# A change to a kernel

A Trainium2 kernel in raw Bass. Each change is traced through the code before it is run; then its result is given, and at the end why.

## The inputs

From the reference program:

~~~python
kernel_name = 'mk_conv_preact_d2_conv_nhwc256_r4_a4f553'
~~~

The reference program's inputs, by name, type and shape:

~~~text
x: float32 [8, 32, 32, 64]
L0_conv_wg: float32 [3, 3, 64]
L0_conv_wg1: float32 [3, 3, 64]
L0_conv_g_gamma: float32 [64]
L0_conv_g_beta: float32 [64]
L0_conv_g_mean: float32 [64]
L0_conv_g_var: float32 [64]
L0_conv_g1_gamma: float32 [64]
L0_conv_g1_beta: float32 [64]
L0_conv_g1_mean: float32 [64]
L0_conv_g1_var: float32 [64]
L0_conv_out_gamma: float32 [64]
L0_conv_out_beta: float32 [64]
L0_conv_out_mean: float32 [64]
L0_conv_out_var: float32 [64]
L1_conv_W: float32 [3, 3, 64, 64]
L1_conv_b: float32 [64]
~~~

## The kernel

This version passes the check below. Parts that the changes do not touch are left out, as marked.

~~~python
from contextlib import ExitStack
from concourse import mybir
B, H, W, C = 8, 32, 32, 64
TILES = 2
BT = B // TILES
N = W * C
HALF = N // 2
BANK = 512
CP = 4
CG = C // CP
PITCH = C + 2
ROWS = W + 2
STEPS = 5
DT = 0.2
BN_EPS, GN1_EPS, GN2_EPS = 1e-3, 1e-5, 1e-5
GROUPS = 32
PER_GROUP = H * W * (C // GROUPS)
PAIRS = W // 2
HP = H + 2
NCOEF = 7
# ... lines 21 to 44 stand in the diff
    ALU, ACT, AX = mybir.AluOpType, mybir.ActivationFunctionType, mybir.AxisListType
    jobs = job_table()
    job_no = {name: i for i, (name, _) in enumerate(jobs)}
# ... lines 48 to 52 left out
    with ExitStack() as ctx:
        def sb(name, shape, dt=f32):
            return ctx.enter_context(nc.sbuf_tensor(name, shape, dt))
        def sem(name):
            return ctx.enter_context(nc.semaphore(name))
        coef = sb("coef", [128, TILES, NCOEF, N])
        state = sb("state", [128, TILES, 2, ROWS, PITCH])
        ring = sb("ring", [128, RING, N])
        hi = sb("hi", [128, (PAIRS + 1) * BT * HP], f32r)
        lo = sb("lo", [128, (PAIRS + 1) * BT * HP], f32r)
        sobel_m = sb("sobel_m", [128, 4, 128], f32r)
# ... lines 64 to 66 left out
        smooth = sb("smooth", [128, CP, 32])
        diff = sb("diff", [128, CP, 32])
# ... lines 69 to 72 left out
        ones = sb("ones", [128, 128])
# ... lines 74 to 77 left out
        bn4o = sb("bn4o", [CP, 2, 2 * CG])
        bnp = sb("bnp", [128, 2, 2, CG])
        outp = sb("outp", [128, 5])
        outw = sb("outw", [128, 4])
        gsum = sb("gsum", [128, TILES, 4, GROUPS])
        rs_in = sb("rs_in", [128, GROUPS])
# ... lines 84 to 86 left out
        wred = sb("wred", [128, 8])
        stats = sb("stats", [128, BT, 6])
        mv = sb("mv", [128, TILES, BT, 2])
        minus16 = sb("minus16", [128, 1])
        gn2 = sb("gn2", [128, TILES, 6, BT])
# ... lines 92 to 99 stand in the diff
        wtern = coef[:, 1, 6, 18 * C:27 * C]
        sT = [state[:, t, 1, :, :].rearrange("p r q -> p (r q)")[:, 0:N] for t in range(TILES)]
        gT = [ring[:, 0, :], ring[:, 1, :]]
        gN = [coef[:, t, 6, :] for t in range(TILES)]
        g1N = sT
        def h_at(t, k, dw=0, dc=0, w0=0, w1=W):
            return state[:, t, k % 2, 1 + dw + w0:1 + dw + w1, 1 + dc:1 + dc + C]
        def wc(ap):
            return ap.rearrange("p (w c) -> p w c", c=C)
        def half(ap, h):
            return ap[:, h * HALF:(h + 1) * HALF]
        def slot_ap(name):
            return psum[:, slot_of[name], :]
        taps_in, bn_in, outp_in, wl_in = sem("taps_in"), sem("bn_in"), sem("outp_in"), sem("wl_in")
        x_loaded = [sem("x_loaded0"), sem("x_loaded1")]
        x_again = [sem("x_again0"), sem("x_again1")]
        out_stored = sem("out_stored")
        pe_job = sem("pe_job")
        slot_free = [sem(f"slot_free{q}") for q in range(SLOTS)]
        pool_step, dve_step, act_step = sem("pool_step"), sem("dve_step"), sem("act_step")
# ... lines 120 to 125 stand in the diff
        s_ready, s_hi, s_lo, s_halo = sem("s_ready"), sem("s_hi"), sem("s_lo"), sem("s_halo")
        s_reordered, den_const = sem("s_reordered"), sem("den_const")
        rs_asked, rs_given = sem("rs_asked"), sem("rs_given")
        bn4_ready, outw_ready = sem("bn4_ready"), sem("outw_ready")
        sobel_m_ready, dense_m_ready = sem("sobel_m_ready"), sem("dense_m_ready")
        c14_ready, u_ready, y_ready, sb_ready, d_ready, coef_ready = (sem(n) for n in (
            "c14_ready", "u_ready", "y_ready", "sb_ready", "d_ready", "coef_ready"))
        product, ring_free = sem("product"), sem("ring_free")
        halo_ready, s_scaled = sem("halo_ready"), sem("s_scaled")
        wabs_ready, kept_ready, alpha_ready, tern_ready = (sem(n) for n in (
            "wabs_ready", "kept_ready", "alpha_ready", "tern_ready"))
        mv_ready, q_ready, norm_ready, xn_ready, xh_ready, xl_ready = (sem(n) for n in (
            "mv_ready", "q_ready", "norm_ready", "xn_ready", "xh_ready", "xl_ready"))
        pads_ready, odd_ready, sum_ready = sem("pads_ready"), sem("odd_ready"), sem("sum_ready")
        def wait_job(eng, name):
            eng.wait_ge(pe_job, job_no[name] + 1)
        def wait_reader(eng, name):
            eng.wait_ge(slot_free[slot_of[name]], uses_before[name] + 1)
        def frees(ins, name):
            ins.then_inc(slot_free[slot_of[name]], 1)
# ... lines 146 to 162 stand in the diff
            for i, col in enumerate(out_cols):
                for k in range(2):
                    sp.dma_start(outp[64 * k:64 * k + 64, i:i + 1], col).then_inc(outp_in, 16)
            for t in range(TILES):
                sp.wait_ge(product, products_through(STEPS - 1, t) - products_of(STEPS - 1) + 1)
                sp.dma_start(coef[:, t, 1, :], x_nat[t]).then_inc(x_again[t], 16)
            for t in range(TILES):
                for h in range(2):
                    wait_reader(sp, f"tb_{t}_{h}")
                    sp.dma_start(half(out_nat[t], h), half(coef[:, t, 4, :], h)).then_inc(out_stored, 16)
            sp.wait_ge(out_stored, 16 * 2 * TILES)
        @blk.gpsimd
        def _(pool):
            steps = [0]
            def then(ins):
                steps[0] += 1
                ins.then_inc(pool_step, 1)
                pool.wait_ge(pool_step, steps[0])
# ... lines 181 to 185 left out
            nc.gpsimd.memset(minus16[:, :], -(2 * DT) ** 2).then_inc(den_const, 1)
            then(nc.gpsimd.memset(spread4[:, :, :], 0.0))
            select(spread4[:, :, :], [[-1, CP], [0, 32]], 0, 1, 1.0).then_inc(spread_ready, 1)
            then(nc.gpsimd.memset(block[:, :, :], 1.0))
            then(select(block[:, :, :], [[-32, CP], [0, 32]], 0, 1, 0.0, ALU.is_ge))
            then(select(block[:, :, :], [[32, CP], [0, 32]], 31, -1, 0.0, ALU.is_ge))
            then(nc.gpsimd.memset(near[:, :, :, :], 0.0))
# ... lines 193 to 199 stand in the diff
            then(select(smooth[:, :, :], [[-32, CP], [-1, 32]], 0, 1, 2.0))
            then(select(smooth[:, :, :], [[-32, CP], [-1, 32]], -1, 1, 1.0))
            then(select(smooth[:, :, :], [[-32, CP], [-1, 32]], 1, 1, 1.0))
            then(times_block(smooth[:, :, :]))
            then(select(smooth[:, :, :], [[-32, CP], [FAR, 32]], -1, 1, 2.0))
            select(smooth[:, :, :], [[-32, CP], [FAR, 32]], -30 - 31 * FAR, 1, 2.0).then_inc(sobel_src, 1)
            then(nc.gpsimd.memset(diff[:, :, :], 0.0))
            then(select(diff[:, :, :], [[-32, CP], [-1, 32]], -1, 1, 1.0))
            then(select(diff[:, :, :], [[-32, CP], [-1, 32]], 1, 1, -1.0))
            then(times_block(diff[:, :, :]))
# ... lines 210 to 215 stand in the diff
                part = pairavg[64 * k:64 * k + 64, :, :, :]
                then(select(part, [[0, 2], [-2, GROUPS], [0, 2]], 0, 1, 0.0, ALU.is_ge))
                select(part, [[0, 2], [2, GROUPS], [0, 2]], 1, -1, 0.0, ALU.is_ge).then_inc(pairavg_ready, 1)
                pool.wait_ge(pairavg_ready, k + 1)
            wait_job(pool, "gx_1_1")
            nc.gpsimd.memset(hi[:, :].bitcast(f32), 0.0).then_inc(pads_ready, 1)
            nc.gpsimd.memset(lo[:, :].bitcast(f32), 0.0).then_inc(pads_ready, 1)
        @blk.scalar
        def _(act):
            steps, asked = [0], [0]
            def then(ins):
                steps[0] += 1
                ins.then_inc(act_step, 1)
                act.wait_ge(act_step, steps[0])
            def copy(dst, src, func=ACT.Copy, **kw):
                return nc.scalar.activation(dst, src, func, **kw)
            def rsqrt_first(p, n):
                asked[0] += 1
                act.wait_ge(rs_asked, asked[0])
                then(copy(rs_ln[0:p, 0:n], rs_in[0:p, 0:n], ACT.Ln))
                copy(rs_y[0:p, 0:n], rs_ln[0:p, 0:n], ACT.Exp, scale=-0.5).then_inc(rs_given, 1)
            def square_of(t):
                act.wait_ge(xm_ready, t + 1)
                copy(wc(square), h_at(t, 0), ACT.Square).then_inc(sq_ready, 1)
            def wrap(t, k, done):
                s = state[:, t, k % 2, :, :]
                copy(s[:, 0, 1:1 + C], s[:, W, 1:1 + C]).then_inc(done, 1)
                copy(s[:, W + 1, 1:1 + C], s[:, 1, 1:1 + C]).then_inc(done, 1)
                copy(s[:, 1:1 + W, 0:1], s[:, 1:1 + W, C:C + 1]).then_inc(done, 1)
# ... lines 245 to 252 stand in the diff
                copy(sT[t].rearrange("p (g a w) -> p g a w", a=CP, w=W),
                     h_at(t, 0).rearrange("p w (a g) -> p g a w", g=CG)).then_inc(s_reordered, 1)
            def to_depthwise(t, h):
                wait_job(act, f"t2_{t}_1")
                frees(copy(half(sT[t], h), slot_ap(f"t2_{t}_{h}")), f"t2_{t}_{h}")
            def sobel_square(t, g, h):
                name = f"{('gy', 'gx')[g]}_{t}_{h}"
                wait_job(act, name)
                frees(copy(half(coef[:, t, g, :], h), slot_ap(name), ACT.Square, scale=0.5), name)
            def bn_relu(t, conv, h):
# ... lines 263 to 266 left out
                for j in range(CG // 2):
                    cg = h * (CG // 2) + j
                    ins = copy(gT[conv][:, cg * 128:cg * 128 + 128], slot_ap(name)[:, j * 128:j * 128 + 128],
# ... lines 270 to 277 left out
            def c14(t):
                wait_reader(act, f"gx_{t}_0")
                wait_reader(act, f"gx_{t}_1")
                copy(coef[:, t, 2, :], coef[:, t, 1, :], bias=1.0 + 2.0 * DT).then_inc(c14_ready, 1)
            def reciprocal_first(t):
                act.wait_ge(u_ready, t + 1)
                act.wait_ge(den_const, 1)
                then(copy(coef[:, t, 2, :], coef[:, t, 3, :], ACT.Ln, bias=minus16[:, 0:1]))
                copy(coef[:, t, 4, :], coef[:, t, 2, :], ACT.Exp, scale=-1.0).then_inc(y_ready, 1)
                act.wait_ge(y_ready, 2 * t + 1)
                copy(coef[:, t, 5, :], coef[:, t, 4, :], scale=-2.0 * DT).then_inc(y_ready, 1)
            def d_of(t):
                act.wait_ge(sb_ready, t + 1)
                copy(coef[:, t, 0, :], coef[:, t, 2, :], scale=-1.0, bias=1.0).then_inc(d_ready, 1)
                copy(coef[:, t, A0, :], coef[:, t, 2, :], scale=-2.0, bias=1.0).then_inc(d_ready, 1)
            nc.scalar.preload_act_table_set("natural_log_exp_and_others")
            for i, row in enumerate(bn_rows):
# ... lines 295 to 371 stand in the diff
                           bias=outw[:, 3:4]), f"th_{t}_{h}")
            def normalise(t):
                act.wait_ge(norm_ready, t + 1)
# ... lines 375 to 381 left out
            def to_odd_pairs(t):
# ... lines 383 to 386 left out
                for dst, src in ((hi, coef[:, t, 5, :]), (lo, coef[:, t, 6, :])):
# ... lines 388 to 391 left out
                    copy(d[0:64, BT:, 1:1 + H], s[64:128, :, :]).then_inc(odd_ready, 1)
                    copy(d[64:128, 0:PAIRS * BT, 1:1 + H], s[0:64, :, :]).then_inc(odd_ready, 1)
            def relu_dense(t, h):
                act.wait_ge(alpha_ready, 1)
                wait_job(act, f"cf_{t}_{h}")
                frees(copy(half(coef[:, t, 0, :], h), slot_ap(f"cf_{t}_{h}"), ACT.Relu, scale=wred[:, 7:8],
                           bias=outp[:, 4:5]), f"cf_{t}_{h}")
# ... lines 399 to 431 stand in the diff
            V = nc.vector
            def then(ins):
                steps[0] += 1
                ins.then_inc(dve_step, 1)
                dve.wait_ge(dve_step, steps[0])
            def signal(ins, done, value):
                ins.then_inc(done, 1)
                dve.wait_ge(done, value)
            def stt(out_ap, in0, scalar, in1, op0, op1):
                return V.scalar_tensor_tensor(out=out_ap, in0=in0, scalar=scalar, in1=in1, op0=op0, op1=op1)
            def leave(name):
                frees(V.memset(wred[:, 6:7], 0.0), name)
            def rsqrt(p, n, dst, ask):
# ... lines 445 to 456 left out
            def sum_x(t):
                dve.wait_ge(x_loaded[t], 16)
                V.tensor_reduce(gsum[:, t, 0, :], x_in[t].rearrange("p (w g c) -> p g w c", g=GROUPS, c=2),
                                AX.XY, ALU.add).then_inc(xsum_ready, 1)
            def centre(t):
                wait_job(dve, f"mean_{t}")
                ins = V.tensor_scalar(gsum[:, t, 1, :], slot_ap(f"mean_{t}")[:, 0:GROUPS], 1.0 / PER_GROUP, None,
# ... lines 464 to 468 left out
            def sum_squares(t):
                dve.wait_ge(sq_ready, t + 1)
                signal(V.tensor_reduce(gsum[:, t, 2, :], square.rearrange("p (w g c) -> p g w c", g=GROUPS, c=2),
                                       AX.XY, ALU.add), vsum_ready, t + 1)
            def scale_s(t):
                wait_job(dve, f"var_{t}")
                ask = V.tensor_scalar(rs_in[:, :], slot_ap(f"var_{t}")[:, 0:GROUPS], 1.0 / PER_GROUP, GN1_EPS,
                                      ALU.mult, ALU.add)
                rsqrt(128, GROUPS, gsum[:, t, 3, :], ask)
                s = grouped(h_at(t, 0))
                leave(f"var_{t}")
# ... lines 480 to 489 stand in the diff
            m4 = compact.rearrange("p (k g) w -> p k g w", g=CG)
            tv = taps[:, :].rearrange("p (k x g) -> p k x g", x=3, g=CG)
            def tap(d):
# ... lines 493 to 503 stand in the diff
                  V.tensor_scalar(rs_in[0:CP, 0:2 * CG], bn4[:, 3, :], BN_EPS, None, ALU.add))
            then(V.tensor_tensor(bn4w[:, 1, :], bn4w[:, 0, :], gamma, ALU.mult))
# ... lines 506 to 538 stand in the diff
                then(stt(c[3], c[2], -2.0, c[5], ALU.add, ALU.mult))
# ... lines 540 to 580 stand in the diff
                if n in sum_ends:
                    k, t = sum_ends[n]
                    wait_job(dve, f"acc_{k}_{t}_1")
                else:
# ... lines 585 to 590 stand in the diff
                signal(V.tensor_tensor(wc(ring[:, slot, :]), wc(coef[:, t, a, :]), h_at(t, k, dw, dc), ALU.mult),
                       product, made[0])
            def rest(t, k):
                old = h_at(t, k + 1)
                if k == 1:
                    dve.wait_ge(s_scaled, t + 1)
# ... lines 597 to 600 left out
            def total(t, k):
# ... lines 602 to 629 left out
            def second_norm(t):
# ... lines 631 to 636 left out
            def lower_half(t):
                dve.wait_ge(xh_ready, t + 1)
                signal(V.tensor_tensor(coef[:, t, 6, :], coef[:, t, 3, :], coef[:, t, 5, :], ALU.subtract),
                       xl_ready, t + 1)
            def output_sum(t):
                for h in range(2):
# ... lines 643 to 672 stand in the diff
            mm = nc.tensor.matmul
            def take(name):
# ... lines 675 to 677 left out
            def small(name, n, lhsT, rhs):
                mm(take(name)[:, 0:n], lhsT, rhs, start=True, stop=True).then_inc(pe_job, 1)
            def turns(name, blocks):
                dst = take(name)
                for j, src in enumerate(blocks):
                    ins = nc.tensor.transpose(dst[:, j * 128:j * 128 + 128], src, ident[:, :])
                ins.then_inc(pe_job, 1)
            def to_depthwise(t, h):
                pe.wait_ge(s_reordered, t + 1)
                turns(f"t2_{t}_{h}", [half(sT[t], h)[:, j * 128:j * 128 + 128] for j in range(CG // 2)])
            def sobel(t, g, h):
# ... lines 689 to 713 left out
            def depthwise(t, conv, h):
# ... lines 715 to 719 left out
                for j in range(CG // 2):
# ... lines 721 to 723 left out
                    for dy, o, i in ((1, slice(0, H), slice(0, H)), (0, slice(1, H), slice(0, H - 1)),
                                     (2, slice(0, H - 1), slice(1, H))):
                        ins = mm(to[:, :, o], taps_m[:, 48 * conv + 16 * dy + cg, :], src[:, :, i],
                                 start=(dy == 1), stop=(dy == 2))
                ins.then_inc(pe_job, 1)
            def back(t, conv, h):
                wait_reader(pe, f"cv_{t}_{conv}_{h}")
# ... lines 731 to 737 stand in the diff
                    pe.wait_ge(product, summed[0] + 1)
                    src = ring[:, summed[0] % RING, :]
                    summed[0] += 1
                    for q in range(4):
                        ins = mm(dst[q // 2][:, (q % 2) * BANK:(q % 2 + 1) * BANK], ident[:, :],
                                 src[:, q * BANK:(q + 1) * BANK], start=(i == 0), stop=(i == count - 1))
                        if i == count - 1 and q == 1:
# ... lines 745 to 750 stand in the diff
            def h_paired(t):
                for h in range(2):
                    wait_reader(pe, f"acc_{STEPS - 1}_{t}_{h}")
                    paired(t, "th", wc(coef[:, t, 3, :]), h)
            def x_paired(t):
                pe.wait_ge(x_again[t], 16)
                for h in range(2):
                    paired(t, "tx", wc(coef[:, t, 1, :]), h)
            def group_mean2(t):
                pe.wait_ge(mv_ready, t + 1)
                small(f"mean2_{t}", BT, pairavg[:, :, :, :].rearrange("p a b c -> p (a b c)"), mv[:, t, :, 0])
# ... lines 762 to 770 stand in the diff
                        to = dst[:, bank * BANK:(bank + 1) * BANK].rearrange("p (r h) -> p r h", h=H)
                        steps = [(b, dy, part) for b in range(2) for dy in range(3) for part in (hi, lo)]
                        for i, (b, dy, part) in enumerate(steps):
                            rows = part[:, :].rearrange("p (r h) -> p r h", h=HP)
                            ins = mm(to, dense_m[:, b, dy, :], rows[:, (j0 + b) * BT:(j0 + b + 4) * BT, dy:dy + H],
                                     start=(i == 0), stop=(i == len(steps) - 1))
                    ins.then_inc(pe_job, 1)
# ... lines 778 to 782 left out
            spreadm = spread4[:, :, :].rearrange("p a b -> p (a b)")
            pe.wait_ge(spread_ready, 1)
            pe.wait_ge(taps_in, 32)
            small("wtaps", 2 * 9 * CG, spreadm, taps4[:, :, :, :].rearrange("p a k g -> p (a k g)"))
# ... lines 787 to 794 stand in the diff
            small("mean_1", GROUPS, blockm, gsum[:, 1, 0, :])
            pe.wait_ge(ident_ready, 1)
            to_depthwise(0, 0)
            to_depthwise(0, 1)
            pe.wait_ge(sobel_m_ready, 4)
# ... lines 800 to 812 stand in the diff
            back(0, 0, 1)
            to_depthwise(1, 0)
            to_depthwise(1, 1)
            back(0, 1, 0)
            back(0, 1, 1)
            pe.wait_ge(kept_ready, 1)
# ... lines 819 to 851 stand in the diff
          "L0_conv_g_mean", "L0_conv_g1_mean", "L0_conv_g_var", "L0_conv_g1_var", "L0_conv_out_gamma",
          "L0_conv_out_beta", "L0_conv_out_mean", "L0_conv_out_var", "L1_conv_b", "L1_conv_W"]
# ... lines 854 to 870 left out
~~~

## The check

Each version is built for the chip and then run in the instruction-level simulator with its race detector on. The run must end, and the outputs must be finite and agree with the reference within bounds. A version can fail by a data race, a semaphore race, a deadlock, NaN or inf, wrong values, a read of memory that it has not written, or a refusal by the build. The simulator fills memory that was never written with NaN and refuses most reads of bytes that still belong to an earlier tile.

## Change 1, to the kernel above

~~~diff
--- before.py
+++ after.py
@@ -21,24 +21,26 @@
 A0, AE, FS, AXM, AXP, AYM, AYP = 1, 3, 0, 6, 4, 2, 5
 RING = 3
 SLOTS = 4
+ORDER = [(0, 0), (1, 0), (0, 1), (2, 0), (1, 1), (3, 0), (2, 1), (4, 0), (3, 1), (4, 1)]
 FAR = 200
 def job_table():
-    early = ["wtaps", "mean_0", "bnrow", "var_0", "mean_1", "t2_0_0", "t2_0_1",
-             "gy_0_0", "gy_0_1", "gx_0_0", "gx_0_1", "wsum", "var_1",
-             "cv_0_0_0", "cv_0_0_1", "cv_0_1_0", "bk_0_0_0", "cv_0_1_1", "bk_0_0_1", "t2_1_0", "t2_1_1",
+    early = ["wtaps", "mean_0", "var_0", "mean_1", "t2_0_0", "t2_0_1",
+             "gy_0_0", "gy_0_1", "gx_0_0", "gx_0_1", "bnrow", "var_1",
+             "cv_0_0_0", "cv_0_0_1", "wsum", "cv_0_1_0", "bk_0_0_0", "cv_0_1_1", "bk_0_0_1", "t2_1_0", "t2_1_1",
              "bk_0_1_0", "bk_0_1_1", "alpha",
-             "cv_1_0_0", "cv_1_0_1", "cv_1_1_0", "bk_1_0_0", "cv_1_1_1", "bk_1_0_1", "bk_1_1_0",
-             "gy_1_0", "gy_1_1", "bk_1_1_1", "gx_1_0", "gx_1_1"]
+             "cv_1_0_0", "cv_1_0_1", "gy_1_0", "gy_1_1", "gx_1_0", "gx_1_1",
+             "cv_1_1_0", "bk_1_0_0", "cv_1_1_1", "bk_1_0_1", "bk_1_1_0", "bk_1_1_1"]
     jobs = [(name, i % SLOTS) for i, name in enumerate(early)]
     def halves(name, t):
         return [(f"{name}_{t}_{h}", 2 * t + h) for h in range(2)]
-    for k in range(STEPS):
-        for t in range(TILES):
-            if (k, t) == (STEPS - 1, 1):
-                jobs += halves("th", 0) + halves("tx", 0)
-            jobs += [(f"acc_{k}_{t}_{h}", 2 * t + h) for h in range(2)]
-    jobs += [("mean2_0", 0)] + halves("th", 1) + halves("tx", 1) + [("var2_0", 1), ("mean2_1", 2)]
-    jobs += halves("cf", 0) + [("var2_1", 3)] + halves("tb", 0) + halves("cf", 1) + halves("tb", 1)
+    for k, t in ORDER:
+        if (k, t) == (STEPS - 2, 1):
+            jobs += halves("th", 0) + halves("tx", 0)
+        if (k, t) == (STEPS - 1, 1):
+            jobs += [("mean2_0", 0), ("var2_0", 1)]
+        jobs += [(f"acc_{k}_{t}_{h}", 2 * t + h) for h in range(2)]
+    jobs += [("cf_0_0", 0)] + halves("th", 1) + halves("tx", 1) + [("cf_0_1", 1)]
+    jobs += [("mean2_1", 2), ("var2_1", 3)] + halves("tb", 0) + halves("cf", 1) + halves("tb", 1)
     return jobs
 def network(nc, x, wg, wg1, bn_rows, out_cols, conv_w, out):
     f32, f32r, i32 = mybir.dt.float32, mybir.dt.float32r, mybir.dt.int32
@@ -92,8 +94,7 @@
         psum = ctx.enter_context(nc.psum_tensor("psum", [128, SLOTS, HALF], f32))
         x_in = [ring[:, t, :] for t in range(TILES)]
         square = ring[:, 2, :]
-        scratch = ring[:, 2, :]
-        compact = coef[:, 0, 0:2, :].rearrange("p a n -> p (a n)")[:, 0:96 * 32].rearrange("p (m w) -> p m w", w=32)
+        compact = coef[:, 0, 5:7, :].rearrange("p a n -> p (a n)")[:, 0:96 * 32].rearrange("p (m w) -> p m w", w=32)
         taps_m = coef[:, 1, 0:6, :].rearrange("p a n -> p (a n)").rearrange("p (m n) -> p m n", n=128)
         wl = coef[:, 1, 6, 0:9 * C]
         wabs = coef[:, 1, 6, 9 * C:18 * C]
@@ -120,6 +121,7 @@
         spread_ready, near_ready, ident_ready, sobel_src = (sem(n) for n in (
             "spread_ready", "near_ready", "ident_ready", "sobel_src"))
         ones_ready, pairavg_ready, zero_ready = sem("ones_ready"), sem("pairavg_ready"), sem("zero_ready")
+        first_zeros = sem("first_zeros")
         compact_ready, taps_m_ready = sem("compact_ready"), sem("taps_m_ready")
         xsum_ready, xm_ready, sq_ready, vsum_ready = (sem(n) for n in (
             "xsum_ready", "xm_ready", "sq_ready", "vsum_ready"))
@@ -146,17 +148,19 @@
         def products_of(k):
             return 4 if k == 0 else 5
         def products_through(k, t):
-            return TILES * sum(products_of(kk) for kk in range(k)) + products_of(k) * (t + 1)
+            return sum(products_of(kk) for kk, _ in ORDER[:ORDER.index((k, t)) + 1])
+        def states_through(k, t):
+            return sum(kk < STEPS - 1 for kk, _ in ORDER[:ORDER.index((k, t)) + 1])
         x_nat = x.rearrange("(t b) h w c -> t (b h) (w c)", t=TILES)
         out_nat = out.rearrange("(t b) h w c -> t (b h) (w c)", t=TILES)
         blk = ctx.enter_context(nc.Block())
         @blk.sync
         def _(sp):
+            sp.dma_start(x_in[0], x_nat[0]).then_inc(x_loaded[0], 16)
             for conv, src in enumerate((wg, wg1)):
                 sp.dma_start(taps4[:, conv, :, :],
                              src.rearrange("y x (a g) -> a (y x) g", g=CG)).then_inc(taps_in, 16)
-            for t in range(TILES):
-                sp.dma_start(x_in[t], x_nat[t]).then_inc(x_loaded[t], 16)
+            sp.dma_start(x_in[1], x_nat[1]).then_inc(x_loaded[1], 16)
             for k in range(2):
                 sp.dma_start(wl[64 * k:64 * k + 64, :].rearrange("i (k o) -> i k o", o=C),
                              conv_w.rearrange("y x i o -> i (y x) o")).then_inc(wl_in, 16)
@@ -193,7 +197,6 @@
             for d in range(3):
                 then(select(near[:, d, :, :], [[-32, CP], [-1, 32]], 1 - d, 1, 1.0))
                 times_block(near[:, d, :, :]).then_inc(near_ready, 1)
-            nc.gpsimd.memset(coef[:, 1, 0:6, :].rearrange("p a n -> p (a n)"), 0.0).then_inc(zero_ready, 1)
             then(nc.gpsimd.memset(ident[:, :], 0.0))
             select(ident[:, :], [[-1, 128]], 0, 1, 1.0).then_inc(ident_ready, 1)
             then(nc.gpsimd.memset(smooth[:, :, :], 0.0))
@@ -210,6 +213,7 @@
             then(select(diff[:, :, :], [[0, CP], [1, 32]], 0, 0, 0.0, ALU.is_gt))
             select(diff[:, :, :], [[0, CP], [-1, 32]], 31, 0, 0.0, ALU.is_gt).then_inc(sobel_src, 1)
             nc.gpsimd.memset(ones[:, :], 1.0).then_inc(ones_ready, 1)
+            nc.gpsimd.memset(coef[:, 1, 3:6, :].rearrange("p a n -> p (a n)"), 0.0).then_inc(zero_ready, 1)
             nc.gpsimd.memset(dense_m[:, :, :, :].bitcast(f32), 0.0).then_inc(zero_ready, 1)
             then(nc.gpsimd.memset(pairavg[:, :, :, :], 0.25))
             for k in range(2):
@@ -245,8 +249,7 @@
                 copy(s[:, 1:1 + W, C + 1:C + 2], s[:, 1:1 + W, 1:2]).then_inc(done, 1)
             def split_hi(t):
                 act.wait_ge(s_ready, t + 1)
-                if t:
-                    wait_job(act, "gx_0_1")
+                wait_job(act, "gx_0_1")
                 copy(wc(hi[:, 0:N]), h_at(t, 0)).then_inc(s_hi, 1)
             def reorder(t):
                 act.wait_ge(s_ready, t + 1)
@@ -295,77 +298,76 @@
                 act.dma_start(bn4[:, i // 2, (i % 2) * CG:(i % 2 + 1) * CG], row).then_inc(bn_in, 16)
             wait_job(act, "wtaps")
             frees(copy(taps[:, :], slot_ap("wtaps")[:, 0:2 * 9 * CG]), "wtaps")
+            square_of(0)
+            act.wait_ge(sobel_src, 2)
+            for i, (m, scale) in enumerate(((smooth, 1.0), (smooth, -1.0), (diff, 1.0), (diff, 2.0))):
+                copy(sobel_m[:, i, :], m[:, :, :].rearrange("p a b -> p (a b)"), scale=scale)\
+                    .then_inc(sobel_m_ready, 1)
+            rsqrt_first(128, GROUPS)
+            reorder(0)
+            to_depthwise(0, 0)
+            to_depthwise(0, 1)
+            square_of(1)
             rsqrt_first(CP, 2 * CG)
-            square_of(0)
-            act.wait_ge(compact_ready, 1)
-            act.wait_ge(zero_ready, 1)
-            for conv in range(2):
+            def expand(conv):
+                act.wait_ge(compact_ready, 1)
+                act.wait_ge((first_zeros, zero_ready)[conv], 1)
                 for q in range(CP):
                     p = slice(32 * q, 32 * q + 32)
                     m = slice(48 * conv, 48 * conv + 48)
                     copy(taps_m[p, m, 32 * q:32 * q + 32], compact[p, m, :]).then_inc(taps_m_ready, 1)
-                if conv == 0:
-                    rsqrt_first(128, GROUPS)
-                    wait_job(act, "bnrow")
-                    frees(copy(bnp[:, :, :, :].rearrange("p a b c -> p (a b c)"), slot_ap("bnrow")[:, 0:4 * CG]),
-                          "bnrow")
-            act.wait_ge(sobel_src, 2)
-            for i, (m, scale) in enumerate(((smooth, 1.0), (smooth, -1.0), (diff, 1.0), (diff, 2.0))):
-                copy(sobel_m[:, i, :], m[:, :, :].rearrange("p a b -> p (a b)"), scale=scale)\
-                    .then_inc(sobel_m_ready, 1)
-            reorder(0)
-            split_hi(0)
-            wrap(0, 0, s_halo)
-            to_depthwise(0, 0)
-            to_depthwise(0, 1)
+            expand(0)
+            sobel_square(0, 0, 0)
+            sobel_square(0, 0, 1)
+            rsqrt_first(128, GROUPS)
+            rsqrt_first(128, 1)
+            sobel_square(0, 1, 0)
+            sobel_square(0, 1, 1)
+            c14(0)
+            wait_job(act, "bnrow")
+            frees(copy(bnp[:, :, :, :].rearrange("p a b c -> p (a b c)"), slot_ap("bnrow")[:, 0:4 * CG]), "bnrow")
+            wait_reader(act, "bnrow")
+            expand(1)
+            act.wait_ge(taps_m_ready, 2 * CP)
+            reciprocal_first(0)
+            split_hi(1)
+            bn_relu(0, 0, 0)
+            bn_relu(0, 0, 1)
+            reorder(1)
             act.wait_ge(wl_in, 32)
             copy(wabs, wl, ACT.Abs, accum_out=wred[:, 0:1]).then_inc(wabs_ready, 1)
-            act.wait_ge(vsum_ready, 1)
-            square_of(1)
-            for g in range(2):
-                for h in range(2):
-                    sobel_square(0, g, h)
-            rsqrt_first(128, GROUPS)
-            c14(0)
-            wait_reader(act, "bnrow")
-            bn_relu(0, 0, 0)
-            reorder(1)
-            split_hi(1)
-            reciprocal_first(0)
-            bn_relu(0, 0, 1)
+            wrap(0, 0, s_halo)
             bn_relu(0, 1, 0)
             to_natural(0, 0, 0)
             bn_relu(0, 1, 1)
             to_natural(0, 0, 1)
+            d_of(0)
             to_depthwise(1, 0)
             to_depthwise(1, 1)
-            wrap(1, 0, s_halo)
-            d_of(0)
             to_natural(0, 1, 0)
             to_natural(0, 1, 1)
+            wrap(1, 0, s_halo)
+            bn_relu(1, 0, 0)
+            bn_relu(1, 0, 1)
+            for g in range(2):
+                for h in range(2):
+                    sobel_square(1, g, h)
+            c14(1)
             act.wait_ge(tern_ready, 1)
             act.wait_ge(zero_ready, 2)
             tern = wtern.rearrange("p (y x o) -> p y x o", y=3, x=3)
             for b, k, m, dx in ((0, 0, 0, 0), (0, 1, 0, 1), (0, 1, 1, 0), (1, 0, 0, 2), (1, 0, 1, 1), (1, 1, 1, 2)):
                 copy(dense_m[64 * k:64 * k + 64, b, :, 64 * m:64 * m + 64], tern[64 * k:64 * k + 64, :, dx, :])\
                     .then_inc(dense_m_ready, 1)
-            bn_relu(1, 0, 0)
-            bn_relu(1, 0, 1)
             bn_relu(1, 1, 0)
             act.wait_ge(dense_m_ready, 6)
             to_natural(1, 0, 0)
             bn_relu(1, 1, 1)
             to_natural(1, 0, 1)
             to_natural(1, 1, 0)
-            sobel_square(1, 0, 0)
-            sobel_square(1, 0, 1)
             to_natural(1, 1, 1)
-            sobel_square(1, 1, 0)
-            sobel_square(1, 1, 1)
-            c14(1)
             reciprocal_first(1)
             d_of(1)
-            rsqrt_first(128, 1)
             def relu_bn_out(t, h):
                 wait_job(act, f"th_{t}_{h}")
                 frees(copy(half(coef[:, t, 0, :], h), slot_ap(f"th_{t}_{h}"), ACT.Relu, scale=outw[:, 2:3],
@@ -399,33 +401,34 @@
             def take_out(t, h):
                 wait_job(act, f"tb_{t}_{h}")
                 frees(copy(half(coef[:, t, 4, :], h), slot_ap(f"tb_{t}_{h}")), f"tb_{t}_{h}")
-            for k in range(STEPS - 1):
-                for t in range(TILES):
-                    if k == 0:
-                        act.wait_ge(product, products_through(0, t))
-                        copy(h_at(t, 0), h_at(t, 0), scale=1.0 + DT).then_inc(s_scaled, 1)
+            for k, t in ORDER[:-1]:
+                if k == 0:
+                    act.wait_ge(product, products_through(0, t))
+                    copy(h_at(t, 0), h_at(t, 0), scale=1.0 + DT).then_inc(s_scaled, 1)
+                if k < STEPS - 1:
+                    if k == STEPS - 2 and t == 1:
+                        act.wait_ge(outw_ready, 1)
+                        relu_bn_out(0, 0)
+                        relu_bn_out(0, 1)
                     wait_reader(act, f"acc_{k}_{t}_0")
                     wait_reader(act, f"acc_{k}_{t}_1")
                     wrap(t, k + 1, halo_ready)
-            act.wait_ge(outw_ready, 1)
-            for h in range(2):
-                relu_bn_out(0, h)
-            for h in range(2):
-                relu_bn_out(1, h)
             rsqrt_first(128, BT)
             normalise(0)
             to_odd_pairs(0)
+            relu_dense(0, 0)
+            relu_bn_out(1, 0)
+            relu_bn_out(1, 1)
+            relu_dense(0, 1)
             rsqrt_first(128, BT)
             normalise(1)
-            for h in range(2):
-                relu_dense(0, h)
+            take_out(0, 0)
+            take_out(0, 1)
             to_odd_pairs(1)
-            for h in range(2):
-                take_out(0, h)
-            for h in range(2):
-                relu_dense(1, h)
-            for h in range(2):
-                take_out(1, h)
+            relu_dense(1, 0)
+            relu_dense(1, 1)
+            take_out(1, 0)
+            take_out(1, 1)
         @blk.vector
         def _(dve):
             steps, asked = [0], [0]
@@ -480,10 +483,10 @@
                 signal(V.tensor_tensor(s, s, over_w(gsum[:, t, 3, :]), ALU.mult), s_ready, t + 1)
             def split_lo(t):
                 dve.wait_ge(s_hi, t + 1)
-                if t:
-                    wait_job(dve, "gx_0_1")
                 signal(V.tensor_tensor(wc(lo[:, 0:N]), h_at(t, 0), wc(hi[:, 0:N].bitcast(f32)), ALU.subtract),
                        s_lo, t + 1)
+            V.memset(coef[:, 1, 0:3, :].rearrange("p a n -> p (a n)"), 0.0).then_inc(first_zeros, 1)
+            sum_x(0)
             dve.wait_ge(near_ready, 3)
             then(V.tensor_reduce(tapmask[:, :, :], near[:, :, :, :].rearrange("p d a w -> p d w a"), AX.X, ALU.add))
             wait_reader(dve, "wtaps")
@@ -493,11 +496,16 @@
                 return tv[:, :, d, :].unsqueeze(3).broadcast_to([128, 6, CG, 32])
             def mask(d):
                 return tapmask[:, d, :].unsqueeze(1).unsqueeze(1).broadcast_to([128, 6, CG, 32])
+            centre(0)
             then(V.tensor_tensor(m4, tap(1), mask(1), ALU.mult))
+            sum_squares(0)
+            sum_x(1)
+            scale_s(0)
+            signal(V.tensor_copy(wc(hi[:, 0:N]), h_at(0, 0)), s_hi, 1)
+            split_lo(0)
+            centre(1)
             then(V.copy_predicated(m4, mask(0).bitcast(i32), tap(0)))
-            sum_x(0)
             signal(V.copy_predicated(m4, mask(2).bitcast(i32), tap(2)), compact_ready, 1)
-            centre(0)
             dve.wait_ge(bn_in, 16 * 8)
             gamma, beta, mean = bn4[:, 0, :], bn4[:, 1, :], bn4[:, 2, :]
             rsqrt(CP, 2 * CG, bn4w[:, 0, :],
@@ -506,33 +514,35 @@
             then(V.tensor_tensor(bn4w[:, 2, :], bn4w[:, 1, :], mean, ALU.mult))
             then(V.tensor_tensor(bn4w[:, 2, :], beta, bn4w[:, 2, :], ALU.subtract))
             signal(V.tensor_scalar(bn4o[:, :, :], bn4w[:, 1:3, :], DT, None, ALU.mult), bn4_ready, 1)
-            sum_squares(0)
-            sum_x(1)
-            scale_s(0)
-            centre(1)
-            split_lo(0)
             sum_squares(1)
-            wait_job(dve, "wsum")
-            ins = V.tensor_scalar(wred[:, 1:2], slot_ap("wsum")[:, 0:1], 1.0 / (2 * 9 * C * C), 0.7, ALU.mult,
-                                  ALU.mult)
-            frees(ins, "wsum")
-            wait_reader(dve, "wsum")
-            then(V.tensor_scalar(wred[:, 2:3], wred[:, 1:2], -1.0, None, ALU.mult))
-            then(V.tensor_scalar(wtern, wabs, wred[:, 1:2], None, ALU.is_gt))
-            then(V.tensor_reduce(wred[:, 4:5], wtern, AX.X, ALU.add))
-            then(V.tensor_tensor(wtern, wtern, wabs, ALU.mult))
-            signal(V.tensor_reduce(wred[:, 3:4], wtern, AX.X, ALU.add), kept_ready, 1)
-            then(V.tensor_scalar(wabs, wl, wred[:, 1:2], None, ALU.is_ge))
-            then(V.tensor_scalar(wl, wl, wred[:, 2:3], None, ALU.is_le))
-            signal(V.tensor_tensor(wtern, wabs, wl, ALU.subtract), tern_ready, 1)
             scale_s(1)
-            def coefficients(t):
+            dve.wait_ge(outp_in, 16 * 10)
+            rsqrt(128, 1, outw[:, 0:1], V.tensor_scalar(rs_in[:, 0:1], outp[:, 3:4], BN_EPS, None, ALU.add))
+            then(V.tensor_tensor(outw[:, 2:3], outw[:, 0:1], outp[:, 0:1], ALU.mult))
+            then(V.tensor_tensor(outw[:, 1:2], outw[:, 2:3], outp[:, 2:3], ALU.mult))
+            signal(V.tensor_tensor(outw[:, 3:4], outp[:, 1:2], outw[:, 1:2], ALU.subtract), outw_ready, 1)
+            def ternary():
+                wait_job(dve, "wsum")
+                ins = V.tensor_scalar(wred[:, 1:2], slot_ap("wsum")[:, 0:1], 1.0 / (2 * 9 * C * C), 0.7, ALU.mult,
+                                      ALU.mult)
+                frees(ins, "wsum")
+                wait_reader(dve, "wsum")
+                then(V.tensor_scalar(wred[:, 2:3], wred[:, 1:2], -1.0, None, ALU.mult))
+                then(V.tensor_scalar(wtern, wabs, wred[:, 1:2], None, ALU.is_gt))
+                then(V.tensor_reduce(wred[:, 4:5], wtern, AX.X, ALU.add))
+                then(V.tensor_tensor(wtern, wtern, wabs, ALU.mult))
+                signal(V.tensor_reduce(wred[:, 3:4], wtern, AX.X, ALU.add), kept_ready, 1)
+                then(V.tensor_scalar(wabs, wl, wred[:, 1:2], None, ALU.is_ge))
+                then(V.tensor_scalar(wl, wl, wred[:, 2:3], None, ALU.is_le))
+                signal(V.tensor_tensor(wtern, wabs, wl, ALU.subtract), tern_ready, 1)
+            def denominator(t):
+                dve.wait_ge(c14_ready, t + 1)
+                if t:
+                    wait_job(dve, "cv_1_1_1")
+                signal(stt(coef[:, t, 3, :], coef[:, t, 0, :], 1.0 + 2 * DT, coef[:, t, 2, :], ALU.add, ALU.mult),
+                       u_ready, t + 1)
+            def diffusivities(t):
                 c = [coef[:, t, i, :] for i in range(NCOEF)]
-                s = h_at(t, 0)
-                dve.wait_ge(c14_ready, t + 1)
-                signal(stt(c[3], c[0], 1.0 + 2 * DT, c[2], ALU.add, ALU.mult), u_ready, t + 1)
-                if t == 0:
-                    split_lo(1)
                 dve.wait_ge(y_ready, 2 * t + 1)
                 then(stt(c[2], c[3], -(2 * DT) ** 2, c[4], ALU.add, ALU.mult))
                 dve.wait_ge(y_ready, 2 * t + 2)
@@ -540,41 +550,36 @@
                 then(stt(c[4], c[1], 1.0, c[3], ALU.add, ALU.mult))
                 then(stt(c[5], c[0], 1.0, c[3], ALU.add, ALU.mult))
                 signal(V.tensor_tensor(c[2], c[4], c[5], ALU.add), sb_ready, t + 1)
+            def divergence(t):
                 for h in range(2):
                     wait_reader(dve, f"bk_{t}_0_{h}")
                     wait_reader(dve, f"bk_{t}_1_{h}")
-                g, g1, e, e1 = wc(gN[t]), wc(g1N[t]), wc(c[3]), wc(scratch)
+                g, g1, e, e1 = wc(gN[t]), wc(g1N[t]), wc(coef[:, t, 3, :]), wc(coef[:, t, 2, :])
                 V.tensor_tensor(e[:, 1:W - 1, :], g[:, 0:W - 2, :], g[:, 2:W, :], ALU.subtract)
                 V.tensor_tensor(e[:, 0, :], g[:, W - 1, :], g[:, 1, :], ALU.subtract)
                 then(V.tensor_tensor(e[:, W - 1, :], g[:, W - 2, :], g[:, 0, :], ALU.subtract))
+                dve.wait_ge(d_ready, 2 * t + 2)
                 V.tensor_tensor(e1[:, :, 1:C - 1], g1[:, :, 0:C - 2], g1[:, :, 2:C], ALU.subtract)
                 V.tensor_tensor(e1[:, :, 0:1], g1[:, :, C - 1:C], g1[:, :, 1:2], ALU.subtract)
                 then(V.tensor_tensor(e1[:, :, C - 1:C], g1[:, :, C - 2:C - 1], g1[:, :, 0:1], ALU.subtract))
-                then(V.tensor_tensor(c[3], c[3], scratch, ALU.add))
-                dve.wait_ge(d_ready, 2 * t + 2)
+                then(V.tensor_tensor(coef[:, t, 3, :], coef[:, t, 3, :], coef[:, t, 2, :], ALU.add))
+            def over_channels(t):
+                c = [coef[:, t, i, :] for i in range(NCOEF)]
                 then(stt(c[AE], c[3], -1.0, c[0], ALU.mult, ALU.mult))
-                then(stt(scratch, c[A0], 1.0 + DT, c[AE], ALU.mult, ALU.add))
                 then(V.tensor_tensor(g1N[t], g1N[t], c[0], ALU.mult))
                 then(V.tensor_tensor(c[AYM], c[5], g1N[t], ALU.subtract))
                 then(V.tensor_tensor(c[AYP], c[5], g1N[t], ALU.add))
-                then(stt(h_at(t, 1), wc(scratch), DT, s, ALU.add, ALU.mult))
                 then(V.tensor_tensor(c[6], c[6], c[0], ALU.mult))
+            def first_centre(t):
+                c = [coef[:, t, i, :] for i in range(NCOEF)]
+                s = h_at(t, 0)
+                then(stt(h_at(t, 1), wc(c[AE]), -1.0, s, ALU.add, ALU.mult))
                 then(stt(wc(c[FS]), wc(c[0]), 2 * DT, s, ALU.mult, ALU.mult))
+                then(stt(h_at(t, 1), wc(c[FS]), (2.0 + 2 * DT) / (2 * DT), h_at(t, 1), ALU.mult, ALU.add))
+            def over_columns(t):
+                c = [coef[:, t, i, :] for i in range(NCOEF)]
                 then(V.tensor_tensor(c[AXP], c[4], c[6], ALU.add))
-                signal(stt(c[AXM], c[6], -2.0, c[AXP], ALU.mult, ALU.add), coef_ready, t + 1)
-            coefficients(0)
-            wait_job(dve, "alpha")
-            then(V.reciprocal(wred[:, 5:6], slot_ap("alpha")[:, 1:2]))
-            ins = V.tensor_tensor(wred[:, 7:8], slot_ap("alpha")[:, 0:1], wred[:, 5:6], ALU.mult)
-            ins.then_inc(alpha_ready, 1)
-            dve.wait_ge(alpha_ready, 1)
-            leave("alpha")
-            coefficients(1)
-            dve.wait_ge(outp_in, 16 * 10)
-            rsqrt(128, 1, outw[:, 0:1], V.tensor_scalar(rs_in[:, 0:1], outp[:, 3:4], BN_EPS, None, ALU.add))
-            then(V.tensor_tensor(outw[:, 2:3], outw[:, 0:1], outp[:, 0:1], ALU.mult))
-            then(V.tensor_tensor(outw[:, 1:2], outw[:, 2:3], outp[:, 2:3], ALU.mult))
-            signal(V.tensor_tensor(outw[:, 3:4], outp[:, 1:2], outw[:, 1:2], ALU.subtract), outw_ready, 1)
+                then(stt(c[AXM], c[6], -2.0, c[AXP], ALU.mult, ALU.add))
             made = [0]
             sum_ends = {products_through(k, t): (k, t) for k in range(STEPS) for t in range(TILES)}
             def wait_summed(n):
@@ -585,6 +590,8 @@
                     dve.wait_ge(ring_free, n - sum(end < n for end in sum_ends))
             def multiply(t, k, a, dw, dc):
                 slot = made[0] % RING
+                if (k, t) == ORDER[0]:
+                    wait_job(dve, "bk_1_1_1")
                 if made[0] >= RING:
                     wait_summed(made[0] - RING + 1)
                 made[0] += 1
@@ -643,30 +650,59 @@
                     wait_reader(dve, f"cf_{t}_{h}")
                     signal(V.tensor_tensor(half(coef[:, t, 3, :], h), half(coef[:, t, 0, :], h),
                                            half(coef[:, t, 2, :], h), ALU.add), sum_ready, 2 * t + h + 1)
-            before = None
-            for k in range(STEPS):
+            def step(k, t, before=None, then_do=()):
+                if k == 0:
+                    dve.wait_ge(s_halo, 4 * (t + 1))
+                else:
+                    dve.wait_ge(halo_ready, 4 * states_through(k - 1, t))
+                rest(t, k)
                 terms = [(AYM, 0, -1), (AYP, 0, 1), (AXM, -1, 0), (AXP, 1, 0)] + [(AE, 0, 0)] * (k > 0)
-                for t in range(TILES):
-                    if k == 0:
-                        dve.wait_ge(s_halo, 4 * (t + 1))
-                    else:
-                        dve.wait_ge(halo_ready, 4 * (TILES * (k - 1) + t + 1))
-                    rest(t, k)
-                    for i, (a, dw, dc) in enumerate(terms):
-                        multiply(t, k, a, dw, dc)
-                        if i == 0 and before:
-                            total(*before)
-                    before = (t, k)
+                for i, (a, dw, dc) in enumerate(terms):
+                    multiply(t, k, a, dw, dc)
+                    if i == 0 and before:
+                        total(*before)
+                    for at, what in then_do:
+                        if at == i:
+                            what()
+            denominator(0)
+            split_lo(1)
+            diffusivities(0)
+            ternary()
+            divergence(0)
+            over_channels(0)
+            first_centre(0)
+            denominator(1)
+            over_columns(0)
+            diffusivities(1)
+            step(0, 0)
+            divergence(1)
+            total(0, 0)
+            wait_job(dve, "alpha")
+            then(V.reciprocal(wred[:, 5:6], slot_ap("alpha")[:, 1:2]))
+            ins = V.tensor_tensor(wred[:, 7:8], slot_ap("alpha")[:, 0:1], wred[:, 5:6], ALU.mult)
+            ins.then_inc(alpha_ready, 1)
+            dve.wait_ge(alpha_ready, 1)
+            leave("alpha")
+            over_channels(1)
+            step(1, 0)
+            first_centre(1)
+            total(0, 1)
+            over_columns(1)
+            step(0, 1)
+            before = (1, 0)
+            for k, t in ORDER[3:-1]:
+                step(k, t, before)
+                before = (t, k)
             residual(0)
             total(*before)
             spread(0)
+            step(STEPS - 1, 1, None, ((0, lambda: second_norm(0)), (3, lambda: lower_half(0))))
+            total(1, STEPS - 1)
             residual(1)
-            second_norm(0)
+            output_sum(0)
             spread(1)
-            lower_half(0)
             second_norm(1)
             lower_half(1)
-            output_sum(0)
             output_sum(1)
         @blk.tensor
         def _(pe):
@@ -731,7 +767,7 @@
                 turns(f"bk_{t}_{conv}_{h}",
                       [gT[conv][:, cg * 128:cg * 128 + 128] for cg in range(h * (CG // 2), (h + 1) * (CG // 2))])
             summed = [0]
-            def sum_products(t, k):
+            def sum_products(t, k, between=()):
                 dst = [take(f"acc_{k}_{t}_{h}") for h in range(2)]
                 count = products_of(k)
                 for i in range(count):
@@ -745,6 +781,9 @@
                             ins.then_inc(pe_job, 1)
                     if i < count - 1:
                         ins.then_inc(ring_free, 1)
+                    for at, what in between:
+                        if at == i:
+                            what()
                 ins.then_inc(pe_job, 1)
             def paired(t, name, src, h):
                 turns(f"{name}_{t}_{h}", [src[:, 2 * j:2 * j + 2, :] for j in range(h * 8, h * 8 + 8)])
@@ -762,9 +801,9 @@
             def group_var2(t):
                 pe.wait_ge(q_ready, t + 1)
                 small(f"var2_{t}", BT, pairavg[:, :, :, :].rearrange("p a b c -> p (a b c)"), gn2[:, t, 2, :])
-            def dense(t):
+            def dense(t, halves):
                 pe.wait_ge(odd_ready, 4 * (t + 1))
-                for h in range(2):
+                for h in halves:
                     dst = take(f"cf_{t}_{h}")
                     for bank in range(2):
                         j0 = 4 * (2 * h + bank)
@@ -787,8 +826,6 @@
             pe.wait_ge(near_ready, 1)
             pe.wait_ge(xsum_ready, 1)
             small("mean_0", GROUPS, blockm, gsum[:, 0, 0, :])
-            pe.wait_ge(bn4_ready, 1)
-            small("bnrow", 4 * CG, spreadm, bn4o[:, :, :].rearrange("p a g -> p (a g)"))
             pe.wait_ge(vsum_ready, 1)
             small("var_0", GROUPS, blockm, gsum[:, 0, 2, :])
             pe.wait_ge(xsum_ready, 2)
@@ -800,13 +837,15 @@
             for g in range(2):
                 for h in range(2):
                     sobel(0, g, h)
-            pe.wait_ge(ones_ready, 1)
-            pe.wait_ge(wabs_ready, 1)
-            small("wsum", 1, ones[:, :], wred[:, 0:1])
+            pe.wait_ge(bn4_ready, 1)
+            small("bnrow", 4 * CG, spreadm, bn4o[:, :, :].rearrange("p a g -> p (a g)"))
             pe.wait_ge(vsum_ready, 2)
             small("var_1", GROUPS, blockm, gsum[:, 1, 2, :])
             depthwise(0, 0, 0)
             depthwise(0, 0, 1)
+            pe.wait_ge(ones_ready, 1)
+            pe.wait_ge(wabs_ready, 1)
+            small("wsum", 1, ones[:, :], wred[:, 0:1])
             depthwise(0, 1, 0)
             back(0, 0, 0)
             depthwise(0, 1, 1)
@@ -819,33 +858,32 @@
             small("alpha", 2, ones[:, :], wred[:, 3:5])
             depthwise(1, 0, 0)
             depthwise(1, 0, 1)
+            for g in range(2):
+                for h in range(2):
+                    sobel(1, g, h)
             depthwise(1, 1, 0)
             back(1, 0, 0)
             depthwise(1, 1, 1)
             back(1, 0, 1)
             back(1, 1, 0)
-            sobel(1, 0, 0)
-            sobel(1, 0, 1)
             back(1, 1, 1)
-            sobel(1, 1, 0)
-            sobel(1, 1, 1)
-            for k in range(STEPS):
-                for t in range(TILES):
-                    if (k, t) == (STEPS - 1, 1):
-                        h_paired(0)
-                        x_paired(0)
+            for k, t in ORDER:
+                if (k, t) == (STEPS - 2, 1):
+                    sum_products(t, k, ((1, lambda: h_paired(0)), (3, lambda: x_paired(0))))
+                    pe.wait_ge(pairavg_ready, 2)
+                    group_mean2(0)
+                    group_var2(0)
+                else:
                     sum_products(t, k)
-            pe.wait_ge(pairavg_ready, 2)
-            group_mean2(0)
+            pe.wait_ge(dense_m_ready, 6)
+            dense(0, (0,))
             h_paired(1)
             x_paired(1)
-            group_var2(0)
+            dense(0, (1,))
             group_mean2(1)
-            pe.wait_ge(dense_m_ready, 6)
-            dense(0)
             group_var2(1)
             out_natural(0)
-            dense(1)
+            dense(1, (0, 1))
             out_natural(1)
     return nc
 _NAMES = ["x", "L0_conv_wg", "L0_conv_wg1", "L0_conv_g_gamma", "L0_conv_g1_gamma", "L0_conv_g_beta", "L0_conv_g1_beta",
~~~

### Trace

1. The hunks, in order.
- `ORDER` and `job_table`: new PSUM job order over four slots. `bnrow`, `wsum`, `gy_1`/`gx_1`, `th`, `tx`, `mean2_0`, `var2_0` and `cf_0` move.
- `scratch` is dropped; `compact` moves to `coef[:, 0, 5:7]`.
- New semaphore `first_zeros`; `products_through` is rewritten and `states_through` added.
- SP: the x loads are reordered.
- Pool: the zeroing of `coef[:, 1, 0:6]` shrinks to `3:6` and moves later.
- ACT: `split_hi` always waits for `gx_0_1`; the early stream, the wrap loop and the tail are reordered.
- DVE: memset of `coef[:, 1, 0:3]`, the tile 0 hi copy, and `coefficients` split into `denominator`, `diffusivities`, `divergence`, `over_channels`, `first_centre` and `over_columns`; `alpha` moves; `step` is new.
- PE: reordered to the table, with `between` hooks and `dense(t, halves)`.

2. Job numbers. The new early list is: wtaps 0, mean_0 1, var_0 2, mean_1 3, t2_0 4-5, gy_0 6-7, gx_0 8-9, bnrow 10, var_1 11, cv_0_0_0 12, cv_0_0_1 13, wsum 14, cv_0_1_0 15, bk_0_0_0 16, cv_0_1_1 17, bk_0_0_1 18, t2_1 19-20, bk_0_1 21-22, alpha 23, cv_1_0 24-25, gy_1 26-27, gx_1 28-29, cv_1_1_0 30, bk_1_0_0 31, cv_1_1_1 32, bk_1_0_1 33, bk_1_1_0 34, bk_1_1_1 35. PE issues exactly this sequence, so `pe_job` counts agree with `job_no`.

3. Zeroing. Is every `taps_m` byte cleared before `expand`? `taps_m` is 96 × 128 = 12288 elements, six rows of N = 2048. Conv 0 covers 48 × 128 = 6144, rows 0-2, cleared by DVE under `first_zeros`; conv 1 covers rows 3-5 under `zero_ready` 1. The next Pool memset also increments `zero_ready`, but each Q7 core takes instructions in order and completion needs all eight, as the Trainium skill's GPSIMD page states, so the first increment is the coef memset's. Closed.

4. `compact` in `coef[:, 0, 5:7]`: 96 × 32 = 3072 elements in rows 5 and 6. Does anything write there before `expand(1)` reads? `sobel_square(0, ...)` writes rows 0-1 and `c14(0)` row 2. `reciprocal_first(0)` writes row 5 only after `act.wait_ge(taps_m_ready, 2 * CP)`, and `to_natural(0, 0, ...)` is later still. Closed by that wait.

5. The rsqrt handshake. ACT calls (128, GROUPS), (CP, 2·CG), (128, GROUPS), (128, 1). DVE asks in `scale_s(0)`, the `bn4w` block, `scale_s(1)`, then the `outw` block. The sizes match in order, with two BT calls at the tail.

6. Slots in the early list, `i % SLOTS`. Slot 3 serves jobs 3, 7, 11, 15, 19, 23, 27, 31 and 35: mean_1, gy_0_1, var_1, cv_0_1_0, t2_1_0, alpha, gy_1_1, bk_1_0_0, bk_1_1_1. The user after `alpha` is therefore `gy_1_1`. Who frees `alpha`, and when? Its only printed release is `leave("alpha")` on DVE.

7. DVE order around it: `denominator(1)`, `over_columns(0)`, `diffusivities(1)`, `step(0, 0)`, `divergence(1)`, `total(0, 0)`, then `wait_job(dve, "alpha")` and `leave("alpha")`. Must an earlier item here have `gy_1_1`? `denominator(1)` begins `dve.wait_ge(c14_ready, t + 1)`, that is 2. ACT's `c14(1)` contains `wait_reader(act, "gx_1_0")` and `wait_reader(act, "gx_1_1")`, and ACT reaches it only after `sobel_square(1, g, h)` for all four jobs, each with `wait_job(act, name)`. So DVE needs PE to have finished jobs 26 to 29.
Besides, `denominator(1)` adds `wait_job(dve, "cv_1_1_1")`, job 32, and `step(0, 0)` adds `wait_job(dve, "bk_1_1_1")`, job 35, before its first product.

8. PE side: after `small("alpha", ...)`, PE runs `cv_1_0_0` (slot 0), `cv_1_0_1` (slot 1), `gy_1_0` (slot 2) and `gy_1_1` (slot 3). The body of `take` is left out, but `wait_reader` shows the count: `slot_free[slot] >= uses_before + 1` means that job was read. Slot 3 has six jobs before `gy_1_1`, so reusing it requires `slot_free3` = 6. Jobs 3, 7, 11, 15 and 19 supply five; the sixth is `leave("alpha")`.
The cycle is: PE at `gy_1_1` waits for DVE `leave("alpha")`; DVE at `denominator(1)` waits for `c14_ready` 2; ACT waits for `gy_1_1` and then `gx_1`; PE has not issued them. If `take` did not wait, the matmul would overwrite an unread `alpha` instead, so the hand-over rests on that wait.

9. Can anything else break the cycle? Was the release earlier in the passing order? There, job 27 was `bk_1_0_0`, and `alpha` was read and left between `coefficients(0)` and `coefficients(1)`, ahead of any wait on tile 1's Sobel results. In the new order both conditions changed: Sobel of tile 1 came forward into slot 3, and the release went behind `denominator(1)`. DVE runs one stream in order, so a wait at `denominator(1)` holds `leave("alpha")` on every schedule.

10. The wrap loop. `states_through` for (0,0), (1,0), (0,1), (2,0), (1,1), (3,0), (2,1), (3,1) gives 1 to 8, in the order in which ACT wraps. A middle trip, `step(2, 0)`, waits for `halo_ready` 8, after `total(0, 1)`; ACT meets it before its `product` wait of 13 for (0,1). Closed.

11. The PE hooks in (3,1): `th_0` comes after product index 1, `tx_0` after index 3, and acc increments at index 4, which matches the table. `h_paired(0)` needs `total(0, 4)`, issued by DVE after the first product of `step(3, 1)`. `group_var2(0)` needs `q_ready` from `spread(0)`, which DVE runs before `step(STEPS - 1, 1)`; `second_norm(0)` is run after the first product of (4,1), before any ring wait on that step's own sums. No cycle there.

12. The tail. `cf_0_0` in slot 0, `th_1`/`tx_1` in slots 2-3, then `cf_0_1` in slot 1 agree between PE, ACT and table. `to_odd_pairs(1)` follows both `relu_dense(0, h)` calls, so `hi` and `lo` are not overwritten under `dense(0)`. Closed.

13. Weighing. The zeroing, `compact`, rsqrt, halo and tail changes hold by the printed lines. The slot 3 cycle through `alpha`, `gy_1_1`, `c14(1)` and `denominator(1)` is independent of timing and is met before the first diffusion step. The forecast is that PE, ACT and DVE wait on each other for ever.

Verdict before the run: it deadlocks (chance of passing: 4 in 100).

### Result

The version deadlocked.

~~~text
DeadlockException: Deadlock detected!
simulate(): machine quiescent with 38 timeline(s) still parked — deadlock:
  core 0 I-1442: parked on SemWait { wait: SyncWait { sync_type: semaphore, id: 113, ant_name: Some("slot_free3"), wait_mode: sem_ge_imm, wait_value: Some(6), wait_reg: None }, receive_overhead_ns: 29 }
  core 0 I-169: parked on SemWait { wait: SyncWait { sync_type: semaphore, id: 109, ant_name: Some("pe_job"), wait_mode: sem_ge_imm, wait_value: Some(30), wait_reg: None }, receive_overhead_ns: 35 }
~~~

## Trying a fix

Step 8 found this cycle. The parked wait for `slot_free3` at 6 is PE's at `gy_1_1`, lacking `leave("alpha")`. The wait for `pe_job` at 30 matches `gx_1_1`, job 29. The message is cut after two of 38. The release must precede `denominator(1)`.

~~~diff
--- before.py
+++ after.py
@@ -672,4 +672,10 @@
             over_channels(0)
             first_centre(0)
+            wait_job(dve, "alpha")
+            then(V.reciprocal(wred[:, 5:6], slot_ap("alpha")[:, 1:2]))
+            ins = V.tensor_tensor(wred[:, 7:8], slot_ap("alpha")[:, 0:1], wred[:, 5:6], ALU.mult)
+            ins.then_inc(alpha_ready, 1)
+            dve.wait_ge(alpha_ready, 1)
+            leave("alpha")
             denominator(1)
             over_columns(0)
@@ -678,10 +684,4 @@
             divergence(1)
             total(0, 0)
-            wait_job(dve, "alpha")
-            then(V.reciprocal(wred[:, 5:6], slot_ap("alpha")[:, 1:2]))
-            ins = V.tensor_tensor(wred[:, 7:8], slot_ap("alpha")[:, 0:1], wred[:, 5:6], ALU.mult)
-            ins.then_inc(alpha_ready, 1)
-            dve.wait_ge(alpha_ready, 1)
-            leave("alpha")
             over_channels(1)
             step(1, 0)
~~~

DVE has already signalled `kept_ready` in `ternary()`, and `divergence(0)` has waited for the readers of jobs 21 and 22, so PE can reach `alpha` without `denominator(1)`. The sixth slot 3 release then frees `gy_1_1`. The count of releases is unchanged. The main risk is a race or a second cycle in the reordered diffusion steps or tail, which the first deadlock kept from running. Chance of passing: 84 in 100.

The patched version passed the check.

The run confirms that the early release removes the deadlock and that the reordered diffusion steps and tail then pass; the patched version was not run on a chip. The patch cures the fault and keeps the new job order. DVE now waits for `alpha` before `denominator(1)`. Directly after `divergence(0)` would serve too. "Must precede" holds as long as PE issues `gx_1_1` after the next user of the slot of `alpha`, which is so in the old table as well as in the new one.

## Why change 1 failed

The rule comes from the code: one instruction stream cannot pass its own wait, so a release behind that wait cannot serve what the wait depends on. Before the change, the `alpha` block stood between `coefficients(0)` and `coefficients(1)`, ahead of the wait for `c14_ready` at 2. The next user of slot 3 was then `bk_1_0_0`, job 27, and PE issued all the Sobel jobs of tile 1 after it. A release behind that wait would have closed a cycle in the old table too: PE would have stopped at `bk_1_0_0`. The late release is thus the fault; the earlier place of the Sobel jobs only changed the job at which PE stopped. The debugging page of the Trainium skill names unsatisfiable semaphore waits as a cause of hangs, so a chip should hang too (not run).

The trace in hindsight. The forecast of a deadlock was right, and for the real cause. Steps 7 and 8 decided it, and they hold. Step 9 goes too far where it counts the forward move of the Sobel jobs as a second condition: the late release alone is enough. The parked wait for `pe_job` at 30 fits Pool's `wait_job(pool, "gx_1_1")`, which is outside the cycle; ACT's wait in the cycle, for `gy_1_1`, is for 28 and is not among the two printed. Step 8 rested on the left-out body of `take`; the printed parked wait on slot 3 settles that doubt. The first message settles nothing about steps 10 to 12, which concern later code; the patched version keeps that code and passed.

To carry over. When a job or a release moves, find for each reused PSUM slot the next job that takes it. Check that the engine releasing the slot meets no earlier wait that depends on that job, or on any job that the same in-order stream issues after it.
